# Attention stages and two gated eight-expert feed-forward layers

A Trainium2 kernel in raw Bass, and a series of changes to it. Each change is traced through the code, then its result is given.

Each engine runs its own instruction queue inside a block, and semaphore counts order the queues against one another. In `experts` the work is 32 items, eight experts times `NCH` = 4 column chunks of `CH` = 512, with weights and gates in slots by expert parity and `hraw`, `hH`, `hL` and `yg` in slots by item parity. The tensor queue computes `up` and `down` on operands split into a high and a low part, the scalar queue applies Gelu or Silu and rounds into `hH`, and the vector queue forms `hL`, the gated product `yg` and the running sum `acc`. The gpsimd queue forms the low weights `wL`, and the sync queue loads weights and gates and, in layer 1, stores the output. Constants such as `FREE_Y` and `FREE_ACC` are added to the semaphores at the start, so that waits on the first, not yet existing predecessors pass.

## The inputs

The reference program's inputs, by name, type and shape:

~~~text
x: float32 [8, 128, 16, 16]
L0_conv_Wq: float32 [16, 128]
L0_conv_bq: float32 [16]
L0_conv_Wk: float32 [16, 128]
L0_conv_bk: float32 [16]
L0_conv_Wv: float32 [128, 128]
L0_conv_bv: float32 [128]
L0_conv_gamma: float32 [1]
L0_conv_Wf: float32 [128, 128]
L0_conv_bn_w: float32 [128]
L0_conv_bn_b: float32 [128]
L0_conv_bn_mean: float32 [128]
L0_conv_bn_var: float32 [128]
L1_conv_Wq: float32 [64, 128]
L1_conv_bq: float32 [64]
L1_conv_Wk: float32 [64, 128]
L1_conv_bk: float32 [64]
L1_conv_Wv: float32 [128, 128]
L1_conv_bv: float32 [128]
L1_conv_Ws: float32 [16, 128]
L1_conv_bs: float32 [16]
L1_conv_We: float32 [16, 128]
L1_conv_be: float32 [16]
L2_attn_Wq: float32 [128, 128]
L2_attn_bq: float32 [128]
L2_attn_Wk: float32 [128, 128]
L2_attn_bk: float32 [128]
L2_attn_Wv: float32 [128, 128]
L2_attn_bv: float32 [128]
L2_attn_Wo: float32 [128, 128]
L2_attn_bo: float32 [128]
L2_ffn_gate_w: float32 [128, 8]
L2_ffn_gate_b: float32 [8]
L2_ffn_w1: float32 [8, 128, 512]
L2_ffn_b1: float32 [8, 512]
L2_ffn_w2: float32 [8, 512, 128]
L2_ffn_b2: float32 [8, 128]
L3_attn_Wq: float32 [128, 128]
L3_attn_Wkv: float32 [128, 256]
L3_attn_Wo: float32 [128, 128]
L3_attn_bo: float32 [128]
L3_ffn_router_w: float32 [128, 8]
L3_ffn_w1: float32 [8, 128, 256]
L3_ffn_w2: float32 [8, 256, 128]
L3_ffn_w3: float32 [8, 128, 256]
~~~

## The kernel

This version passes the check below. Parts that the changes do not touch are left out, as marked.

~~~python
from contextlib import ExitStack
import numpy as np
import concourse.bass as bass
from concourse import mybir
F32 = mybir.dt.float32
F32R = mybir.dt.float32r
BF16 = mybir.dt.bfloat16
ALU = mybir.AluOpType
ACT = mybir.ActivationFunctionType
AX = mybir.AxisListType
P = 128
B = 8
N = 256
S = N // P
T = B * N
H, DH = 8, 16
KD = 16
QK1 = 64
E = 8
TOPK = 2
F2 = 512
F3 = 256
CH = 512
NCH = T // CH
BLK = B * P
FREE_W = 2
FREE_ACC = 2
FREE_H = 3
FREE_Y = NCH + 1
BN_EPS = 1e-5
LN_EPS = 1e-5
PACK = [
# ... lines 33 to 40 left out
AT = {}
# ... lines 42 to 45 left out
NPACK = _at
class Chain:
    def __init__(self, engine, sem):
        self.engine, self.sem, self.base, self.n, self.total = engine, sem, None, 0, 0
    def done(self, ins):
        ins.then_inc(self.sem, 1)
        self.n += 1
        return ins
    def wait(self):
        if self.base is None:
            self.engine.wait_ge(self.sem, self.total + self.n)
        else:
            self.engine.wait_ge(self.sem, self.base + self.n)
    def loop(self, i, per):
        self.total += self.n
# ... lines 61 to 65 left out
def build(nc, a, out):
    ctx = ExitStack()
    with ctx:
        def sb(name, shape, dt=F32):
            return ctx.enter_context(nc.sbuf_tensor(name, shape, dt))
        def sem(name):
            return ctx.enter_context(nc.semaphore(name))
        ps = ctx.enter_context(nc.psum_tensor("ps", [P, 8, CH], F32))
        def psb(bank):
            return ps[:, bank, :].bitcast(BF16)
        w = sb("w", [P, NPACK])
        def wc(name, lo=0, hi=None, rows=P):
            x, y = AT[name]
            return w[0:rows, x + lo:(y if hi is None else x + hi)]
# ... lines 80 to 92 left out
        gd = nc.dram_tensor("gates_scratch", [2, E, T], F32, kind="Internal").ap()
# ... lines 94 to 96 left out
        def own(name, shape, dt=F32):
            return room.enter_context(nc.sbuf_tensor(name, shape, dt))
# ... lines 99 to 132 left out
        def bank(p, k):
            return ps[:, 4 * p + k, :]
        def banks(p, lo, hi):
            return ps[:, 4 * p + lo:4 * p + hi, :]
        @block.sync
        def _(sp):
            early = AT["bias1"][1]
            sp.dma_start(w[:, 0:early], a["pack"][:, 0:early]).then_inc(s_w, 16)
            def images_in(p, i):
                sp.dma_start(xs[:, p, :].rearrange("c (b n) -> c b n", b=2),
                             a["x"][bass.ds(2 * i, 2)].rearrange("b c n -> c b n")).then_inc(m[f"xs{p}"], 16)
            images_in(0, 0)
            images_in(1, 1)
            sp.dma_start(w[:, early:], a["pack"][:, early:]).then_inc(s_w2, 16)
            for p in range(2):
                sp.wait_ge(m["fp"], p + 1)
                images_in(p, 2 + p)
        @block.gpsimd
        def _(pool):
            chp.engine = pool
            chp.done(pool.memset(halfs[:], -0.5))
            pool.wait_ge(s_w, 16)
            chp.done(pool.tensor_scalar(bn_s[:], wc("bn_var"), BN_EPS, None, ALU.add))
            chp.wait()
            chp.done(pool.tensor_tensor(bn_inv[:], bn_s[:], halfs[:, 0:1], ALU.pow))
            chp.wait()
            pool.tensor_tensor(bn_s[:], wc("bn_w"), bn_inv[:], ALU.mult).then_inc(s_set_p, 1)
            pool.wait_ge(s_w2, 16)
            for dst, plain, swapped in ((wb2, "Wqkv2", "Wqk2r"), (bb2, "bqkv2", "bqk2r")):
                for i, (c_, s_) in enumerate((("cosq", "sinq"), ("cosk", "sink"))):
                    def heads(name):
                        return wc(name, i * P, (i + 1) * P).rearrange("p (h d) -> p h d", h=H)[:, None].to_broadcast([P, B, H, DH])
                    def angle(name):
                        return wc(name).rearrange("p (b d) -> p b d", b=B)[:, :, None].to_broadcast([P, B, H, DH])
                    o = dst[:, :, i * P:(i + 1) * P].rearrange("p b (h d) -> p b h d", h=H)
                    turned = rtmp[:].rearrange("p b (h d) -> p b h d", h=H)
                    chp.done(pool.tensor_tensor(o, heads(plain), angle(c_), ALU.mult))
                    chp.done(pool.tensor_tensor(turned, heads(swapped), angle(s_), ALU.mult))
                    chp.wait()
                    chp.done(pool.tensor_tensor(o, o, turned, ALU.add))
                    chp.wait()
            chp.done(pool.tensor_copy(bb2[:, :, 2 * P:], wc("bqkv2", 2 * P, 3 * P)[:, None].to_broadcast([P, B, P])))
            chp.wait()
            pool.memset(acc[:], 0.0).then_inc(s_rot, 1)
        @block.tensor
        def _(pe):
# ... lines 179 to 246 left out
        def _(act):
            act.wait_ge(s_set_v, 3)
            act.preload_act_table(ACT.Exp)
            def values(p, i):
                act.wait_ge(m["vtp"], i + 1)
                act.activation(vT0[:, p], bank(p, 2).rearrange("p (a b) -> p a b", a=4), ACT.Copy).then_inc(m["vt0"], 1)
            def exponentials(p, i):
                act.wait_ge(m["nm"], i + 1)
                for c in range(4):
                    act.activation(A0[:, p, c, :], bank(p, c // 2)[:, (c % 2) * N:(c % 2 + 1) * N], ACT.Exp,
                                   bias=nm0[:, p, c:c + 1], accum_out=sm0[:, p, c:c + 1]).then_inc(m["ex"], 1)
            def copy(p, i):
                act.wait_ge(m["atp"], 2 * i + 1)
                act.activation(AT0[:, p, 0:2, :], bank(p, 2).rearrange("p (a b) -> p a b", a=2), ACT.Copy).then_inc(m["at0a"], 1)
            def norm_relu(p, i):
                act.wait_ge(m["fp"], i + 1)
                act.activation(x1[:, p, :], bank(p, 0), ACT.Relu, bias=bn_t[:], scale=bn_s[:]).then_inc(m["x1"], 1)
            def keys1(p, i):
                act.wait_ge(m["kep"], i + 1)
                act.activation(ke1[:, p, :], bank(p, 0)[0:KD], ACT.Identity, bias=wc("be1", rows=KD)).then_inc(m["ke"], 1)
            def gate_exp(p, i):
                act.wait_ge(m["z"], i + 1)
                act.activation(g1[:, p, :], g1[:, p, :], ACT.Exp, scale=-1.0 / QK1).then_inc(m["ez"], 1)
            def exponentials1(p, i):
                act.wait_ge(m["nm1"], i + 1)
                for b in range(2):
                    act.activation(a1[:, p, b, :], bank(p, 1)[:, b * KD:(b + 1) * KD], ACT.Exp, bias=nm1[:, p, b:b + 1],
                                   accum_out=sm1[:, p, b:b + 1]).then_inc(m["ex1"], 1)
            with act.Fori(0, 2) as j:
                in_step((values, exponentials, copy, norm_relu, gate_exp, keys1, exponentials1), j)
        @block.vector
        def _(dve):
# ... lines 279 to 295 left out
            def normalise(p, i):
                dve.wait_ge(m["ex"], 4 * i + 4)
                chv.done(dve.reciprocal(sm0[:, p, :], sm0[:, p, :]))
                chv.wait()
# ... lines 300 to 347 left out
        def ln_moments(dve, ch, halves, images=range(B)):
            for s in halves:
                for b in images:
                    k = dve.bn_stats(stats[:, s, b, :], t[:, s, b, :])
            ch.done(k)
            ch.wait()
            for s in halves:
                for b in images:
                    k = dve.bn_aggr(mv[:, s, b, :], stats[:, s, b, :])
            ch.done(k)
# ... lines 358 to 360 left out
        def ln_pool(pool, n, s):
            pool.wait_ge(ln["var"], S * n + s + 1)
            pool.tensor_tensor(rstd[:, s, :], var[:, s, :], halfs[:], ALU.pow).then_inc(ln["rst"], 1)
# ... lines 364 to 373 left out
        def flat(banks):
            return banks.rearrange("p a b -> p (a b)")
# ... lines 376 to 380 left out
        def ln_copies(act, n, transposed, done):
            for s in range(S):
                act.wait_ge(transposed, s + 1)
                act.activation(lnT[:, s, :], flat(ps[:, 2 * s:2 * s + 2, :]), ACT.Copy).then_inc(done, 1)
        m2 = {n: sem("at2_" + n) for n in "ltp lt qp qkv ep e pn pp pd red pred otp ot op done tbo".split()}
        block2 = room.enter_context(nc.Block())
        OTB2, FB2 = (0, 4), (2, 6)
        POOLS, PES = (1, 3, 4, 6, 7), (0, 2, 5)
# ... lines 389 to 392 left out
        def multiplied(engine, s, q, out):
            return engine.tensor_tensor(out, qkv[:, s, :, P:2 * P], qkv[:, s, q, 0:P][:, None].to_broadcast([P, B, P]), ALU.mult)
# ... lines 395 to 398 left out
        def _(pool):
            for s in range(S):
                ln_pool(pool, 0, s)
            used = []
            for s in range(S):
                for which, (product, ready, count) in enumerate(((multiplied, "qkv", 2), (weighted, "pn", 1))):
                    pool.wait_ge(m2[ready], count * (s + 1))
                    for q in POOLS:
                        if len(used) >= 2:
                            pool.wait_ge(m2["red"], red_after(*used[-2]))
                        product(pool, s, q, prp[:, len(used) % 2]).then_inc(m2["pp"], 1)
                        used.append((s, which, q))
                    if s == 0 and which == 0:
                        add_bias(pool, 0, "bo2", m2["tbo"])
            ln_pool(pool, 1, 0)
        @block2.scalar
        def _(act):
            act.preload_act_table(ACT.Exp)
            ln_copies(act, 0, m2["ltp"], m2["lt"])
            for s in range(S):
                act.wait_ge(m2["ep"], s + 1)
                act.activation(sc2[:, s], sc2[:, s], ACT.Exp).then_inc(m2["e"], 1)
                act.wait_ge(m2["otp"], s + 1)
                act.activation(oT2[:, s, :], flat(ps[:, OTB2[s]:OTB2[s] + 2, :]), ACT.Copy).then_inc(m2["ot"], 1)
        @block2.tensor
        def _(pe):
            for s in range(S):
                ln_transposes(pe, 0, m2["ltp"], s)
            pe.wait_ge(s_rot, 1)
            for s in range(S):
                for g in range(2):
                    if s == 0:
                        pe.wait_ge(m2["lt"], 2 if g else 1)
                    else:
                        pe.wait_ge(m2["qkv"], g + 1)
                    for b in range(4):
                        i = 4 * g + b
                        lhsT, o = lnT[:, s, i * P:(i + 1) * P], ps[:, 4 * (1 - g) + b, :]
                        pe.matmul(o[:, 0:2 * P], lhsT, wb2[:, i, :], start=True, stop=True)
                        x = pe.matmul(o[:, 2 * P:3 * P], lhsT, wc("Wqkv2", 2 * P, 3 * P), start=True, stop=True)
                    x.then_inc(m2["qp"], 1)
            pe.wait_ge(m2["qkv"], 4)
            for s in range(S):
                for i, q in enumerate(PES):
                    pe.wait_ge(m2["pd"], len(PES) * s + i + 1)
                    o = ps[:, OTB2[s] + q // 4, (q % 4) * P:(q % 4 + 1) * P]
                    for k in range(B):
                        x = pe.matmul(o, prd[:, i % 2, k, :], ident, start=k == 0, stop=k == B - 1)
                    x.then_inc(m2["pred"], 1)
                pe.wait_ge(m2["red"], red_after(s, 1, B - 1))
                for q in range(B):
                    if q not in PES:
                        x = pe.transpose(ps[:, OTB2[s] + q // 4, (q % 4) * P:(q % 4 + 1) * P], o2[:, s, q, :], ident)
                x.then_inc(m2["otp"], 1)
                pe.wait_ge(m2["ot"], s + 1)
                for b in range(B):
                    x = pe.matmul(ps[:, FB2[s] + b // 4, (b % 4) * P:(b % 4 + 1) * P], oT2[:, s, b * P:(b + 1) * P], wc("Wo2"),
                                  start=True, stop=True)
                x.then_inc(m2["op"], 1)
        @block2.vector
        def _(dve):
# ... lines 460 to 466 left out
            def rounds2(s, which, product, total):
                for q in range(B):
# ... lines 469 to 479 left out
                    else:
                        if own_sums:
                            dve.wait_ge(m2["red"], own_sums[-1])
                        if which == 0 and s:
                            dve.wait_ge(m2["pred"], len(PES))
                        chv.done(product(dve, s, q, prd[:, 0]))
                        chv.wait()
                        total(s, q, prd[:, 0]).then_inc(m2["red"], 1)
                        own_sums.append(red_after(s, which, q))
            def over_width(s, q, src):
                return dve.tensor_reduce(sc2[:, s, q], src.rearrange("p k (h d) -> p k h d", h=H), AX.X, ALU.add)
            def over_images(s, q, src):
                return dve.tensor_reduce(o2[:, s, q], src.rearrange("p k e -> p e k"), AX.X, ALU.add)
            def centre(s):
                dve.wait_ge(m2["red"], red_after(s, 0, B - 1))
# ... lines 495 to 534 left out
            add(1)
        gs = {n: sem("gate_" + n) for n in "ltp lt xl lgp ep e g gp gT st".split()}
        def gate_feature_major(xT, s):
            return xT[:].rearrange("p (b s n) -> p b s n", b=B, s=S)[:, :, s, :]
        def experts(layer, w_in, n_up, hid, gate_w, gate_b):
            hc = hid // P
            wcols = (n_up + 1) * hid
            n_bias = hc + 1 if layer == 0 else 0
            room.close()
            R = S * B
# ... lines 545 to 549 left out
            wraw = own(f"wraw_{layer}", [P, 2, wcols + n_bias])
            wH = own(f"wH_{layer}", [P, 2, wcols], F32R)
            wL = own(f"wL_{layer}", [P, 2, wcols], F32R)
            bias = own(f"bias_{layer}", [P, 2, hc + 1])
            G = own(f"G_{layer}", [P, 2, T])
            hraw = own(f"hraw_{layer}", [P, 2, hc, CH])
            hH = own(f"hH_{layer}", [P, 2, hc, CH], F32R)
            hL = own(f"hL_{layer}", [P, 2, hc, CH], F32R)
            yg = own(f"yg_{layer}", [P, 2, CH])
            def rounds(engine):
                for k in range(2 * NCH):
                    yield 0, k, False
                with engine.Fori(1, E // 2 - 1) as j:
                    for k in range(2 * NCH):
                        yield j, k, False
                for k in range(2 * NCH):
                    yield E // 2 - 1, k, True
            z = {n: sem(f"ex{layer}_" + n) for n in "split wH hp act hm hH hl yp yg acc".split()}
            zw = [[sem(f"ex{layer}_{n}{p}") for n in ("w", "ga", "gb")] for p in range(2)]
            fin = {n: sem(f"fin{layer}_" + n) for n in "tp done st".split()}
            nn = 1 + 2 * layer
            blk = room.enter_context(nc.Block())
            @blk.sync
            def _(sp):
                def weights(j, p):
                    sp.wait_ge(z["split"], 2 * j + p + 1)
                    sp.dma_start(wraw[:, p, :], w_in[bass.ds(2 * j + p, 1)].rearrange("e p n -> p (e n)")).then_inc(zw[p][0], 16)
                def gates(j, p):
                    e = 2 * j + p
                    sp.wait_ge(z["yg"], NCH * e + 1)
                    for a_half in range(2):
                        c = slice(a_half * T // 2, (a_half + 1) * T // 2)
                        sp.dma_start(G[:, p, c], gd[layer][bass.ds(e, 1), c].to_broadcast([P, T // 2])).then_inc(zw[p][1 + a_half], 16)
                weights(0, 0)
                weights(0, 1)
                for s in range(S):
                    sp.wait_ge(gs["gT"], S * layer + s + 1)
                    sp.dma_start(gd[layer].rearrange("e (b s n) -> e b s n", b=B, s=S)[:, :, s, :],
                                 gT[:, s, :].rearrange("e (b n) -> e b n", b=B)).then_inc(gs["st"], 16)
                sp.wait_ge(gs["st"], 16 * S * (layer + 1))
                gates(0, 0)
                gates(0, 1)
                with sp.Fori(1, E // 2) as j:
                    for p in range(2):
                        weights(j, p)
                        gates(j, p)
                if layer == 1:
                    for c in range(NCH):
                        sp.wait_ge(z["acc"], (E - 1) * NCH + c + 1 + FREE_ACC)
                        sp.dma_start(out.rearrange("b c n -> c b n")[:, 2 * c:2 * c + 2, :],
                                     acc[:, c * CH:(c + 1) * CH].rearrange("c (b n) -> c b n", b=2)).then_inc(fin["st"], 16)
                    sp.wait_ge(fin["st"], 16 * NCH)
            @blk.gpsimd
            def _(pool):
                pool.sem_inc(z["split"], FREE_W)
                chp.engine = pool
                chp.done(pool.memset(cmp[:], 0.0))
                for s in range(S):
                    if layer == 1 or s == 1:
                        ln_pool(pool, nn, s)
                def lower(j, p):
                    pool.wait_ge(z["wH"], 2 * j + p + 1)
                    pool.tensor_tensor(wL[:, p, 0:wcols], wraw[:, p, 0:wcols], wH[:, p, 0:wcols].bitcast(F32), ALU.subtract).then_inc(z["split"], 1)
                lower(0, 0)
                with pool.Fori(0, E // 2 - 1) as j:
                    lower(j, 1)
                    lower(j + 1, 0)
                lower(E // 2 - 1, 1)
            @blk.scalar
            def _(act):
                act.preload_act_table(ACT.Exp)
                if layer == 1:
                    for c in range(NCH):
                        act.wait_ge(fin["tp"], c + 1)
                        act.activation(acc[:, c * CH:(c + 1) * CH], ps[:, 4 + c, :], ACT.Copy).then_inc(fin["done"], 1)
                for s in range(S):
                    act.wait_ge(gs["ltp"], S * layer + s + 1)
                    act.activation(lnT[:, s, :], flat(ps[:, 2 * s:2 * s + 2, :]), ACT.Copy).then_inc(gs["lt"], 1)
                act.wait_ge(gs["ep"], layer + 1)
                act.activation(pg[:], lg[:], ACT.Exp).then_inc(gs["e"], 1)
                act.preload_act_table(ACT.Gelu if layer == 0 else ACT.Silu)
                for j, k, last in rounds(act):
                    item = 2 * NCH * j + k
                    act.wait_ge(z["hl"], 2 * (item - 1) + FREE_H)
                    def high(g):
                        if g == 0:
                            act.wait_ge(z["yp"], item - 1 + FREE_Y)
                        act.wait_ge(z["act"], item * hc + 2 * g + 2)
                        act.activation(hH[:, k % 2, 2 * g:2 * g + 2, :], hraw[:, k % 2, 2 * g:2 * g + 2, :], ACT.Copy).then_inc(z["hH"], 1)
                    for h in range(hc):
                        act.wait_ge(z["hp"], item * hc + h + 1)
                        if layer == 0:
                            act.activation(hraw[:, k % 2, h, :], ps[:, h, :], ACT.Gelu,
                                           bias=bias[:, k // NCH, h:h + 1]).then_inc(z["act"], 1)
                            if h >= 2:
                                high(h - 2)
                        else:
                            act.activation(hraw[:, k % 2, h, :], ps[:, 2 * h, :], ACT.Silu).then_inc(z["act"], 1)
                    if layer == 1:
                        act.wait_ge(z["yp"], item - 1 + FREE_Y)
                        for h in range(hc):
                            act.wait_ge(z["hm"], item * hc + h + 1)
                            act.activation(hH[:, k % 2, h, :], hraw[:, k % 2, h, :], ACT.Copy).then_inc(z["hH"], 1)
                    if isinstance(j, int) and item == 0:
                        for s in range(S):
                            act.wait_ge(gs["gp"], S * layer + s + 1)
                            act.activation(gT[:, s, :].rearrange("p (a b) -> p a b", a=2), ps[0:E, 4 + 2 * s:6 + 2 * s, :], ACT.Copy).then_inc(gs["gT"], 1)
            @blk.tensor
            def _(pe):
                if layer == 1:
                    for c in range(NCH):
                        for i in range(4):
                            x = pe.transpose(ps[:, 4 + c, i * P:(i + 1) * P], t[:, i % 2, 2 * c + i // 2, :], ident)
                        x.then_inc(fin["tp"], 1)
                LGB = 6
                for s in range(S):
                    ln_transposes(pe, nn, gs["ltp"], s)
                    if layer == 1 and s == 0:
                        pe.wait_ge(fin["done"], NCH)
                    if layer == 0 or s == 1:
                        for g in ((s,) if layer == 0 else range(S)):
                            pe.wait_ge(gs["lt"], S * layer + g + 1)
                            for b in range(B):
# ... lines 673 to 681 left out
                pe.wait_ge(gs["xl"], S * (layer + 1))
                pe.sem_inc(z["yp"], FREE_Y)
                def up(j, k):
                    item, p = 2 * NCH * j + k, k // NCH % 2
                    xa, xb = xH[:, (k % NCH) * CH:(k % NCH + 1) * CH], xL[:, (k % NCH) * CH:(k % NCH + 1) * CH]
                    if k % NCH == 0:
                        pe.wait_ge(z["split"], 2 * j + k // NCH + 1 + FREE_W)
                    for h in range(hc):
                        if not (isinstance(item, int) and item == 0):
                            pe.wait_ge(z["act"] if layer == 0 else z["hm"], (item - 1) * hc + h + 1)
                        for u in range(n_up):
                            at = u * hid + h * P
                            o = ps[:, n_up * h + u, :]
                            pe.matmul(o, wH[:, p, at:at + P], xa, start=True, stop=False)
                            pe.matmul(o, wH[:, p, at:at + P], xb, start=False, stop=False)
                            x = pe.matmul(o, wL[:, p, at:at + P], xa, start=False, stop=True)
                        x.then_inc(z["hp"], 1)
                def down(j, k):
                    item, p = 2 * NCH * j + k, k // NCH
                    if isinstance(j, int) and item == 0:
                        pe.wait_ge(gs["gT"], S * (layer + 1))
                    pe.wait_ge(z["yg"], item - 1 + FREE_Y)
                    pe.wait_ge(z["hl"], 2 * (item + 1) + FREE_H)
                    for h in range(hc):
                        at = n_up * hid + h * P
                        o = ps[:, 4 + k % 2, :]
                        pe.matmul(o, wH[:, p, at:at + P], hH[:, k % 2, h, :], start=h == 0, stop=False)
                        pe.matmul(o, wH[:, p, at:at + P], hL[:, k % 2, h, :], start=False, stop=False)
                        x = pe.matmul(o, wL[:, p, at:at + P], hH[:, k % 2, h, :], start=False, stop=h == hc - 1)
                    x.then_inc(z["yp"], 1)
                def sums_transposed(c):
                    pe.wait_ge(z["acc"], (E - 1) * NCH + c + 1 + FREE_ACC)
                    if c >= 2:
                        pe.wait_ge(fin["done"], c - 1)
                    for i in range(4):
                        x = pe.transpose(ps[:, 6 + c % 2, i * P:(i + 1) * P], acc[:, c * CH + i * P:c * CH + (i + 1) * P], ident)
                    x.then_inc(fin["tp"], 1)
                up(0, 0)
                gates_transposed()
                for j, k, last in rounds(pe):
                    if not (last and k == 2 * NCH - 1):
                        up(j, k + 1)
                    down(j, k)
                    if layer == 0 and last and k >= NCH + 2:
                        sums_transposed(k - NCH - 2)
                if layer == 0:
                    sums_transposed(NCH - 2)
                    sums_transposed(NCH - 1)
            @blk.vector
            def _(dve):
                chv.engine = dve
                half = hc // 2
                def upper(j, p):
                    dve.wait_ge(zw[p][0], 16 * (j + 1))
                    if not isinstance(j, int) or j > 0:
                        dve.wait_ge(z["yp"], NCH * (2 * j + p - 1) + FREE_Y)
                    if layer == 0:
                        dve.tensor_copy(bias[:, p, :], wraw[:, p, wcols:])
                    dve.tensor_copy(wH[:, p, 0:wcols], wraw[:, p, 0:wcols]).then_inc(z["wH"], 1)
                dve.sem_inc(z["hl"], FREE_H)
                dve.sem_inc(z["yg"], FREE_Y)
                dve.sem_inc(z["acc"], FREE_ACC)
                halves = (0, 1) if layer == 1 else (1,)
                for s in halves:
                    ln_moments(dve, chv, [s])
                    ln_variance(dve, chv, s)
                for s in halves:
                    ln_apply(dve, nn, s)
                upper(0, 0)
                for s in range(S):
                    dve.wait_ge(gs["lt"], S * layer + s + 1)
                    lnv = lnT[:, s, :].rearrange("p (b n) -> p b n", b=B)
                    chv.done(dve.tensor_copy(gate_feature_major(xH, s), lnv))
                    chv.wait()
                    dve.tensor_tensor(gate_feature_major(xL, s), lnv, gate_feature_major(xH, s).bitcast(F32), ALU.subtract).then_inc(gs["xl"], 1)
                dve.wait_ge(gs["lgp"], layer + 1)
                lgb = ps[:, 6, 0:R * E].rearrange("p (r e) -> p r e", r=R)
                if gate_b is None:
                    chv.done(dve.tensor_copy(lg[:], lgb))
                else:
                    chv.done(dve.tensor_tensor(lg[:], lgb, wc(gate_b)[:, None].to_broadcast([P, R, E]), ALU.add))
                chv.wait()
# ... lines 764 to 785 left out
                if layer == 0:
                    k.then_inc(gs["g"], 1)
                else:
                    chv.done(k)
                    chv.wait()
                    chv.done(dve.tensor_reduce(gmx[:], lg[:], AX.X, ALU.add))
                    chv.wait()
                    chv.done(dve.reciprocal(gmx[:], gmx[:]))
                    chv.wait()
                    dve.tensor_tensor(lg[:], lg[:], gmx[:, :, None].to_broadcast([P, R, E]), ALU.mult).then_inc(gs["g"], 1)
                def add_sums(c):
                    dve.wait_ge(fin["tp"], c + 1)
                    tc = t[:, :, 2 * c:2 * c + 2, :].rearrange("p s b c -> p b s c")
                    dve.tensor_tensor(tc, tc, ps[:, 6 + c % 2, :].rearrange("p (b s c) -> p b s c", b=2, s=2), ALU.add).then_inc(fin["done"], 1)
                def moments_of_sums(c):
                    dve.wait_ge(fin["done"], c + 1)
                    ln_moments(dve, chv, range(S), (2 * c, 2 * c + 1))
                def gated(j, k):
                    item, p, c = 2 * NCH * j + k, k // NCH, k % NCH
                    dve.wait_ge(z["yp"], item + 1 + FREE_Y)
                    if c % 2 == 0:
                        dve.wait_ge(zw[p][1 + c // 2], 16 * (j + 1))
                    dve.wait_ge(z["acc"], item - 1 + FREE_ACC)
                    gsl = G[:, p, c * CH:(c + 1) * CH]
                    if layer == 0:
                        dve.scalar_tensor_tensor(yg[:, k % 2, :], ps[:, 4 + k % 2, :], bias[:, p, hc:hc + 1],
                                                 gsl, ALU.add, ALU.mult).then_inc(z["yg"], 1)
                    else:
                        dve.tensor_tensor(yg[:, k % 2, :], ps[:, 4 + k % 2, :], gsl, ALU.mult).then_inc(z["yg"], 1)
                def added(j, k):
                    item, c = 2 * NCH * j + k, k % NCH
                    ac = acc[:, c * CH:(c + 1) * CH]
                    dve.wait_ge(z["yg"], item + 1 + FREE_Y)
                    dve.tensor_tensor(ac, ac, yg[:, k % 2, :], ALU.add).then_inc(z["acc"], 1)
                def before(step, j, k):
                    if k > 0:
                        step(j, k - 1)
                    elif not (isinstance(j, int) and j == 0):
                        step(j - 1, 2 * NCH - 1)
                dve.wait_ge(s_rot if layer == 0 else fin["done"], 1 if layer == 0 else NCH)
                for j, k, last in rounds(dve):
                    item = 2 * NCH * j + k
                    if layer == 1:
                        for h in range(hc):
                            dve.wait_ge(z["act"], item * hc + h + 1)
                            dve.tensor_tensor(hraw[:, k % 2, h, :], hraw[:, k % 2, h, :], ps[:, 2 * h + 1, :], ALU.mult).then_inc(z["hm"], 1)
                    if layer == 1:
                        before(gated, j, k)
                    for g in range(2):
                        src, hi = hraw[:, k % 2, g * half:(g + 1) * half, :], hH[:, k % 2, g * half:(g + 1) * half, :]
                        dve.wait_ge(z["hH"], 2 * item + g + 1)
                        dve.tensor_tensor(hL[:, k % 2, g * half:(g + 1) * half, :], src, hi.bitcast(F32), ALU.subtract).then_inc(z["hl"], 1)
                    if layer == 0:
                        before(gated, j, k)
                    before(added, j, k)
                    if k == 1:
                        upper(j, 1)
                    if k == NCH + 1 and not last:
                        upper(j + 1, 0)
                    if layer == 0 and last and k == 2 * NCH - 1:
                        add_sums(0)
                        moments_of_sums(0)
                gated(E // 2 - 1, 2 * NCH - 1)
                added(E // 2 - 1, 2 * NCH - 1)
                if layer == 0:
                    for c in range(1, NCH):
                        add_sums(c)
                        moments_of_sums(c)
                    for s in range(S):
                        ln_variance(dve, chv, s)
        experts(0, a["ex2"], 1, F2, "gate2", "gateb2")
        room.close()
        wq3H, wq3L = own("wq3H", [P, 2 * P], F32R), own("wq3L", [P, 2 * P], F32R)
        wk3H, wk3L = own("wk3H", [P, 2 * P], F32R), own("wk3L", [P, 2 * P], F32R)
        wv3H, wv3L = own("wv3H", [P, P], F32R), own("wv3L", [P, P], F32R)
        wo3 = own("wo3", [P, 3, P], BF16)
        wtmp = own("wtmp", [P, P])
        q3H, q3L = own("q3H", [P, 2, N], F32R), own("q3L", [P, 2, N], F32R)
        k3H, k3S = own("k3H", [P, 2, N], F32R), own("k3S", [P, 2, N], F32R)
# ... lines 865 to 873 left out
        oT3 = own("oT3", [P, N], BF16)
        m3 = {n: sem("at3_" + n) for n in
              "wh wl wr wo ltp lt xl vp vb vr v2 v prj pru prl sp sb sub ex p tp pt op o otp ot fp done tbo".split()}
        block4 = room.enter_context(nc.Block())
        QKB, TB, SB, OB = 0, 1, 2, 6
        def images(engine, step, around=None):
            for g in range(4):
                step(0, g, True)
            with engine.Fori(1, B - 2) as b:
                if around:
                    around(b)
                for g in range(4):
                    step(b, g, False)
            if around:
                around(None)
            for b in (B - 2, B - 1):
                for g in range(4):
                    step(b, g, False)
        def there(b, g):
            return not isinstance(b, int) or b < B
        def fragment(b, g, n):
            return b + (g + n) // 4, (g + n) % 4 // 2, (g + n) % 2
        def ahead(b, g, n):
            return (b, g + n) if g + n < 4 else (b + 1, g + n - 4)
        def by_head(x):
            return x.rearrange("p s (h d) -> p s h d", h=H)
        @block4.gpsimd
        def _(pool):
            for s in range(S):
                ln_pool(pool, 2, s)
            for i, (name, wh, wl) in enumerate((("Wq3", wq3H, wq3L), ("Wk3", wk3H, wk3L), ("Wv3", wv3H, wv3L))):
                pool.wait_ge(m3["wh"], i + 1)
                pool.tensor_tensor(wl[:], wc(name), wh[:].bitcast(F32), ALU.subtract).then_inc(m3["wl"], 1)
            pool.wait_ge(m3["wh"], 4)
            pool.tensor_tensor(wtmp[:], wc("Wo3"), wo3[:, 0], ALU.subtract).then_inc(m3["wr"], 1)
            pool.wait_ge(m3["wr"], 1)
            pool.wait_ge(m3["wh"], 5)
            pool.tensor_tensor(wo3[:, 2], wtmp[:], wo3[:, 1], ALU.subtract).then_inc(m3["wo"], 1)
            add_bias(pool, 2, "bo3", m3["tbo"])
            for b in range(B):
                pool.wait_ge(m3["v2"], b + 1)
                pool.tensor_tensor(vp3[:, b, :, :, 2, :], by_head(v3r[:, b % 2]), vp3[:, b, :, :, 1, :], ALU.subtract).then_inc(m3["v"], 1)
        @block4.scalar
        def _(act):
            act.preload_act_table(ACT.Exp)
            for name, wh in (("Wq3", wq3H[:]), ("Wk3", wk3H[:]), ("Wv3", wv3H[:]), ("Wo3", wo3[:, 0])):
                act.activation(wh, wc(name), ACT.Copy).then_inc(m3["wh"], 1)
            ln_copies(act, 2, m3["ltp"], m3["lt"])
            act.wait_ge(m3["wr"], 1)
            act.activation(wo3[:, 1], wtmp[:], ACT.Copy).then_inc(m3["wh"], 1)
            def upper(b, g, part, bank=QKB):
                act.wait_ge(m3["prj"], 4 * b + 2 * g + part + 1)
                dst, scale = ((q3H, DH ** -0.5), (k3H, 1.0))[part]
                act.activation(dst[:, g, :], ps[:, bank, part * N:(part + 1) * N], ACT.Copy, scale=scale).then_inc(m3["pru"], 1)
            def rounded(b, g):
                i = 4 * b + g
                act.wait_ge(m3["sp"], i + 1)
                if not (isinstance(b, int) and i < 2):
                    act.wait_ge(m3["ex"], 4 * (i - 1))
                act.activation(s3[:, g % 2], ps[:, SB + 2 * (g % 2):SB + 2 * (g % 2) + 2, :].rearrange("p a (s n) -> p (a s) n", s=2), ACT.Copy).then_inc(m3["sb"], 1)
            def exponentials(b, g):
                i = 4 * b + g
                act.wait_ge(m3["sub"], 4 * i + 4)
                if not (isinstance(b, int) and i < 2):
                    act.wait_ge(m3["tp"], i - 1)
                for r in range(4):
                    act.activation(p3[:, g % 2, r, :], s3[:, g % 2, r, :], ACT.Exp, accum_out=sm3[:, g, r:r + 1]).then_inc(m3["ex"], 1)
            def evacuate(b, g):
                i = 4 * b + g
                act.wait_ge(m3["tp"], i + 1)
                if not (isinstance(b, int) and i < 2):
                    act.wait_ge(m3["op"], i - 1)
                act.activation(pT3[:, g % 2].rearrange("p h k n -> p (h k n)"), psb(TB), ACT.Copy).then_inc(m3["pt"], 1)
            for n in range(4):
                upper(*fragment(0, 0, n), bank=n)
            for b in range(B):
                act.wait_ge(m3["vp"], b + 1)
                act.activation(vp3[:, b, :, :, 0, :], by_head(ps[:, 4 + b % 4, 0:N].rearrange("p (s c) -> p s c", s=S)),
                               ACT.Copy).then_inc(m3["vb"], 1)
            rounded(0, 0)
            rounded(0, 1)
            upper(*fragment(0, 0, 4))
            exponentials(0, 0)
            def step(b, g, first):
                if there(*ahead(b, g, 2)):
                    rounded(*ahead(b, g, 2))
                if not (first and g == 0):
                    evacuate(*((b, g - 1) if g else (b - 1, 3)))
                if there(*fragment(b, g, 5)[:2]):
                    upper(*fragment(b, g, 5))
                if there(*ahead(b, g, 1)):
                    exponentials(*ahead(b, g, 1))
            images(act, step)
            evacuate(B - 1, 3)
        @block4.tensor
        def _(pe):
# ... lines 970 to 984 left out
            def scores(b, g):
# ... lines 986 to 990 left out
                for h in (2 * g, 2 * g + 1):
                    r, q = 32 * (h % 4), h // 4
                    for s in range(S):
                        o = ps[:, SB + 2 * (g % 2) + h % 2, s * N:(s + 1) * N]
                        pe.matmul(o, q3H[r:r + 32, q, s * P:(s + 1) * P], k3S[r:r + 32, q, :], start=True, stop=False)
                        x = pe.matmul(o, q3L[r:r + 32, q, s * P:(s + 1) * P], k3S[r:r + 32, q, :], start=False, stop=True)
                x.then_inc(m3["sp"], 1)
            def transposed(b, g):
                i = 4 * b + g
# ... lines 1000 to 1002 left out
                if g in (1, 2) and not (isinstance(b, int) and b == 0):
                    pe.wait_ge(m3["ot" if g == 1 else "done"], b)
                for h in range(2):
                    for kt in range(S):
# ... lines 1007 to 1051 left out
            pe.wait_ge(m3["v"], B)
            def step(b, g, first):
                if there(*ahead(b, g, 3)):
                    scores(*ahead(b, g, 3))
                if not (first and g == 0):
                    values(*((b, g - 1) if g else (b - 1, 3)))
                if g == 1 and not first:
                    out_transposed(b - 1)
                if g == 2 and not first:
                    final(b - 1)
                transposed(b, g)
                if there(*fragment(b, g, 6)[:2]):
                    project(*fragment(b, g, 6))
# ... lines 1065 to 1069 left out
        def _(dve):
# ... lines 1071 to 1073 left out
            for s in range(S):
# ... lines 1075 to 1078 left out
                dve.tensor_tensor(gate_feature_major(xL, s), lnv, gate_feature_major(xH, s).bitcast(F32), ALU.subtract).then_inc(m3["xl"], 1)
            def lower(b, g, part, bank=QKB):
                dve.wait_ge(m3["pru"], 4 * b + 2 * g + part + 1)
                src = ps[:, bank, part * N:(part + 1) * N]
                if part == 0:
                    x = dve.scalar_tensor_tensor(q3L[:, g, :], src, DH ** -0.5, q3H[:, g, :].bitcast(F32), ALU.mult, ALU.subtract)
                else:
                    x = dve.scalar_tensor_tensor(k3S[:, g, :], k3H[:, g, :].bitcast(F32), wc("kmask"), src, ALU.mult, ALU.add)
                x.then_inc(m3["prl"], 1)
# ... lines 1088 to 1093 left out
            def normalise(b, g):
                dve.wait_ge(m3["ex"], 4 * (4 * b + g) + 4)
                chv.done(dve.tensor_copy(smb3[:, g, :], sm3[:, g, :]))
                chv.wait()
# ... lines 1098 to 1130 left out
            lower(*fragment(0, 0, 4))
            def step(b, g, first):
                if there(*ahead(b, g, 1)):
                    centre(*ahead(b, g, 1))
                normalise(b, g)
                if there(*fragment(b, g, 5)[:2]):
                    lower(*fragment(b, g, 5))
                if g == 0 and not first:
                    gather(b - 1)
                if g == 1 and not first:
                    copy_out(b - 1)
                if g == 2 and not first:
                    add(b - 1)
# ... lines 1144 to 1155 left out
def _layout(inp):
    def rows(v):
        return np.tile(np.asarray(v).reshape(1, -1), (P, 1))
# ... lines 1159 to 1164 left out
    def slots(x):
        return np.repeat(x.reshape(P, H, 1, DH), 2, axis=2).reshape(P, 2 * H * DH)
# ... lines 1167 to 1189 left out
    def down(x, hid):
        return x.reshape(E, hid // P, P, P).transpose(0, 2, 1, 3).reshape(E, P, hid)
# ... lines 1192 to 1195 left out
def kernel(**inputs):
# ... lines 1197 to 1200 left out
    args = {k: nc.dram_tensor(f"in_{k}", v.shape, mybir.dt.from_np(v.dtype), kind="ExternalInput").ap() for k, v in arrays.items()}
    out = nc.dram_tensor("out", (B, P, N), F32, kind="ExternalOutput").ap()
# ... lines 1203 to 1206 left out
~~~

## The check

Each version is built for the chip and then run in the instruction-level simulator with its race detector on. The run must end, and the outputs must be finite and agree with the reference within bounds. A version can fail by a data race (a PSUM bank conflict among them), a semaphore race, a deadlock, NaN or inf, wrong values, a read of memory that it has not written, or a refusal by the build. The simulator fills memory that was never written with NaN and refuses most reads of bytes that still belong to an earlier tile.

## Change 1, to the kernel above

~~~diff
--- before.py
+++ after.py
@@ -564,7 +564,7 @@
                         yield j, k, False
                 for k in range(2 * NCH):
                     yield E // 2 - 1, k, True
-            z = {n: sem(f"ex{layer}_" + n) for n in "split wH hp act hm hH hl yp yg acc".split()}
+            z = {n: sem(f"ex{layer}_" + n) for n in "split wH hp act hm hH hl yp yg acc0 acc1".split()}
             zw = [[sem(f"ex{layer}_{n}{p}") for n in ("w", "ga", "gb")] for p in range(2)]
             fin = {n: sem(f"fin{layer}_" + n) for n in "tp done st".split()}
             nn = 1 + 2 * layer
@@ -595,7 +595,7 @@
                         gates(j, p)
                 if layer == 1:
                     for c in range(NCH):
-                        sp.wait_ge(z["acc"], (E - 1) * NCH + c + 1 + FREE_ACC)
+                        sp.wait_ge(z[f"acc{c % 2}"], 16 * (((E - 1) * NCH + c) // 2) + 16)
                         sp.dma_start(out.rearrange("b c n -> c b n")[:, 2 * c:2 * c + 2, :],
                                      acc[:, c * CH:(c + 1) * CH].rearrange("c (b n) -> c b n", b=2)).then_inc(fin["st"], 16)
                     sp.wait_ge(fin["st"], 16 * NCH)
@@ -611,10 +611,16 @@
                     pool.wait_ge(z["wH"], 2 * j + p + 1)
                     pool.tensor_tensor(wL[:, p, 0:wcols], wraw[:, p, 0:wcols], wH[:, p, 0:wcols].bitcast(F32), ALU.subtract).then_inc(z["split"], 1)
                 lower(0, 0)
-                with pool.Fori(0, E // 2 - 1) as j:
-                    lower(j, 1)
-                    lower(j + 1, 0)
-                lower(E // 2 - 1, 1)
+                pool.wait_ge(s_rot if layer == 0 else fin["done"], 1 if layer == 0 else NCH)
+                for e in range(E):
+                    for c in range(NCH):
+                        item = NCH * e + c
+                        pool.wait_ge(z["yg"], item + 1 + FREE_Y)
+                        if item >= 2:
+                            pool.wait_ge(z[f"acc{c % 2}"], 16 * (item // 2))
+                        pool.dma_start(acc[:, c * CH:(c + 1) * CH], yg[:, c % 2, :], accum_op=ALU.add).then_inc(z[f"acc{c % 2}"], 16)
+                        if c == 1 and e + 1 < E:
+                            lower((e + 1) // 2, (e + 1) % 2)
             @blk.scalar
             def _(act):
                 act.preload_act_table(ACT.Exp)
@@ -710,7 +716,7 @@
                         x = pe.matmul(o, wL[:, p, at:at + P], hH[:, k % 2, h, :], start=False, stop=h == hc - 1)
                     x.then_inc(z["yp"], 1)
                 def sums_transposed(c):
-                    pe.wait_ge(z["acc"], (E - 1) * NCH + c + 1 + FREE_ACC)
+                    pe.wait_ge(z[f"acc{c % 2}"], 16 * (((E - 1) * NCH + c) // 2) + 16)
                     if c >= 2:
                         pe.wait_ge(fin["done"], c - 1)
                     for i in range(4):
@@ -735,12 +741,12 @@
                     dve.wait_ge(zw[p][0], 16 * (j + 1))
                     if not isinstance(j, int) or j > 0:
                         dve.wait_ge(z["yp"], NCH * (2 * j + p - 1) + FREE_Y)
+                        dve.wait_ge(z["yg"], NCH * (2 * j + p - 1) + FREE_Y)
                     if layer == 0:
                         dve.tensor_copy(bias[:, p, :], wraw[:, p, wcols:])
                     dve.tensor_copy(wH[:, p, 0:wcols], wraw[:, p, 0:wcols]).then_inc(z["wH"], 1)
                 dve.sem_inc(z["hl"], FREE_H)
                 dve.sem_inc(z["yg"], FREE_Y)
-                dve.sem_inc(z["acc"], FREE_ACC)
                 halves = (0, 1) if layer == 1 else (1,)
                 for s in halves:
                     ln_moments(dve, chv, [s])
@@ -805,24 +811,19 @@
                     dve.wait_ge(z["yp"], item + 1 + FREE_Y)
                     if c % 2 == 0:
                         dve.wait_ge(zw[p][1 + c // 2], 16 * (j + 1))
-                    dve.wait_ge(z["acc"], item - 1 + FREE_ACC)
+                    if not (isinstance(j, int) and item < 2):
+                        dve.wait_ge(z[f"acc{k % 2}"], 16 * NCH * j + 16 * (k // 2))
                     gsl = G[:, p, c * CH:(c + 1) * CH]
                     if layer == 0:
                         dve.scalar_tensor_tensor(yg[:, k % 2, :], ps[:, 4 + k % 2, :], bias[:, p, hc:hc + 1],
                                                  gsl, ALU.add, ALU.mult).then_inc(z["yg"], 1)
                     else:
                         dve.tensor_tensor(yg[:, k % 2, :], ps[:, 4 + k % 2, :], gsl, ALU.mult).then_inc(z["yg"], 1)
-                def added(j, k):
-                    item, c = 2 * NCH * j + k, k % NCH
-                    ac = acc[:, c * CH:(c + 1) * CH]
-                    dve.wait_ge(z["yg"], item + 1 + FREE_Y)
-                    dve.tensor_tensor(ac, ac, yg[:, k % 2, :], ALU.add).then_inc(z["acc"], 1)
                 def before(step, j, k):
                     if k > 0:
                         step(j, k - 1)
                     elif not (isinstance(j, int) and j == 0):
                         step(j - 1, 2 * NCH - 1)
-                dve.wait_ge(s_rot if layer == 0 else fin["done"], 1 if layer == 0 else NCH)
                 for j, k, last in rounds(dve):
                     item = 2 * NCH * j + k
                     if layer == 1:
@@ -837,7 +838,6 @@
                         dve.tensor_tensor(hL[:, k % 2, g * half:(g + 1) * half, :], src, hi.bitcast(F32), ALU.subtract).then_inc(z["hl"], 1)
                     if layer == 0:
                         before(gated, j, k)
-                    before(added, j, k)
                     if k == 1:
                         upper(j, 1)
                     if k == NCH + 1 and not last:
@@ -846,7 +846,6 @@
                         add_sums(0)
                         moments_of_sums(0)
                 gated(E // 2 - 1, 2 * NCH - 1)
-                added(E // 2 - 1, 2 * NCH - 1)
                 if layer == 0:
                     for c in range(1, NCH):
                         add_sums(c)
~~~

The additions into `acc` move from the vector queue to accumulating DMAs issued by the gpsimd queue, counted by parity on `acc0` and `acc1`, with `lower` interleaved among them. Two things are to be checked: whether each accumulating DMA starts only after the previous one on the same `acc` chunk has landed, and whether `gated` overwrites a `yg` slot only after the DMA reading it has finished.

Each accumulating DMA raises `acc0` or `acc1` by 16, chosen by `c % 2`. Before item n the gpsimd queue waits for `16 * (item // 2)`, and exactly n // 2 earlier items share its parity: item 6 waits for 48, from items 0, 2 and 4. The Trainium skill's DMA page says only a DMA's full 16 means landed, and here each semaphore has at most one DMA in flight. Chunk `c` was last added to by item n − 4, of the same parity, so that sum has landed.

`gated` writes `yg[:, k % 2, :]`, last read by item n − 2's DMA. With n = 8j + k, its threshold `16 * NCH * j + 16 * (k // 2)` is 16 · (n // 2), which counts item n − 2. Items 0 and 1 have no predecessor.

Removing `added` also removes a wait on `z["yg"]` from the vector queue. `upper` for expert x ≥ 2 now waits there for 4(x − 1) + 5, which is 4x − 4 products. They include item 4x − 5, the last reader of that `bias` slot.

Verdict: it passes the check.

Result: the version passed the check.

## Change 2, to the kernel above

~~~diff
--- before.py
+++ after.py
@@ -607,14 +607,21 @@
                 for s in range(S):
                     if layer == 1 or s == 1:
                         ln_pool(pool, nn, s)
+                pool.sem_inc(z["acc"], FREE_ACC)
                 def lower(j, p):
                     pool.wait_ge(z["wH"], 2 * j + p + 1)
                     pool.tensor_tensor(wL[:, p, 0:wcols], wraw[:, p, 0:wcols], wH[:, p, 0:wcols].bitcast(F32), ALU.subtract).then_inc(z["split"], 1)
                 lower(0, 0)
-                with pool.Fori(0, E // 2 - 1) as j:
-                    lower(j, 1)
-                    lower(j + 1, 0)
-                lower(E // 2 - 1, 1)
+                if layer == 1:
+                    pool.wait_ge(fin["done"], NCH)
+                for j, k, last in rounds(pool):
+                    if k == 1:
+                        lower(j, 1)
+                    if k == NCH + 1 and not last:
+                        lower(j + 1, 0)
+                    c = k % NCH
+                    pool.wait_ge(z["yg"], 2 * NCH * j + k + 1 + FREE_Y)
+                    pool.tensor_tensor(acc[:, c * CH:(c + 1) * CH], acc[:, c * CH:(c + 1) * CH], yg[:, k % 2, :], ALU.add).then_inc(z["acc"], 1)
             @blk.scalar
             def _(act):
                 act.preload_act_table(ACT.Exp)
@@ -641,8 +648,6 @@
                         if layer == 0:
                             act.activation(hraw[:, k % 2, h, :], ps[:, h, :], ACT.Gelu,
                                            bias=bias[:, k // NCH, h:h + 1]).then_inc(z["act"], 1)
-                            if h >= 2:
-                                high(h - 2)
                         else:
                             act.activation(hraw[:, k % 2, h, :], ps[:, 2 * h, :], ACT.Silu).then_inc(z["act"], 1)
                     if layer == 1:
@@ -740,7 +745,6 @@
                     dve.tensor_copy(wH[:, p, 0:wcols], wraw[:, p, 0:wcols]).then_inc(z["wH"], 1)
                 dve.sem_inc(z["hl"], FREE_H)
                 dve.sem_inc(z["yg"], FREE_Y)
-                dve.sem_inc(z["acc"], FREE_ACC)
                 halves = (0, 1) if layer == 1 else (1,)
                 for s in halves:
                     ln_moments(dve, chv, [s])
@@ -812,17 +816,11 @@
                                                  gsl, ALU.add, ALU.mult).then_inc(z["yg"], 1)
                     else:
                         dve.tensor_tensor(yg[:, k % 2, :], ps[:, 4 + k % 2, :], gsl, ALU.mult).then_inc(z["yg"], 1)
-                def added(j, k):
-                    item, c = 2 * NCH * j + k, k % NCH
-                    ac = acc[:, c * CH:(c + 1) * CH]
-                    dve.wait_ge(z["yg"], item + 1 + FREE_Y)
-                    dve.tensor_tensor(ac, ac, yg[:, k % 2, :], ALU.add).then_inc(z["acc"], 1)
-                def before(step, j, k):
+                def gated_before(j, k):
                     if k > 0:
-                        step(j, k - 1)
+                        gated(j, k - 1)
                     elif not (isinstance(j, int) and j == 0):
-                        step(j - 1, 2 * NCH - 1)
-                dve.wait_ge(s_rot if layer == 0 else fin["done"], 1 if layer == 0 else NCH)
+                        gated(j - 1, 2 * NCH - 1)
                 for j, k, last in rounds(dve):
                     item = 2 * NCH * j + k
                     if layer == 1:
@@ -830,14 +828,18 @@
                             dve.wait_ge(z["act"], item * hc + h + 1)
                             dve.tensor_tensor(hraw[:, k % 2, h, :], hraw[:, k % 2, h, :], ps[:, 2 * h + 1, :], ALU.mult).then_inc(z["hm"], 1)
                     if layer == 1:
-                        before(gated, j, k)
+                        gated_before(j, k)
                     for g in range(2):
                         src, hi = hraw[:, k % 2, g * half:(g + 1) * half, :], hH[:, k % 2, g * half:(g + 1) * half, :]
+                        if layer == 0:
+                            dve.wait_ge(z["act"], item * hc + (g + 1) * half)
+                            if g == 0:
+                                dve.wait_ge(z["yp"], item - 1 + FREE_Y)
+                            dve.tensor_copy(hi, src).then_inc(z["hH"], 1)
                         dve.wait_ge(z["hH"], 2 * item + g + 1)
                         dve.tensor_tensor(hL[:, k % 2, g * half:(g + 1) * half, :], src, hi.bitcast(F32), ALU.subtract).then_inc(z["hl"], 1)
                     if layer == 0:
-                        before(gated, j, k)
-                    before(added, j, k)
+                        gated_before(j, k)
                     if k == 1:
                         upper(j, 1)
                     if k == NCH + 1 and not last:
@@ -846,7 +848,6 @@
                         add_sums(0)
                         moments_of_sums(0)
                 gated(E // 2 - 1, 2 * NCH - 1)
-                added(E // 2 - 1, 2 * NCH - 1)
                 if layer == 0:
                     for c in range(1, NCH):
                         add_sums(c)
~~~

The additions into `acc` move to the gpsimd queue, interleaved with `lower`, and in layer 0 the rounding into `hH` moves from the scalar to the vector queue. Two things are to be checked: whether the vector queue's remaining waits order `gated`'s read of `bias` before `upper` rewrites it, and whether the gpsimd queue's waits on `wH` and `yg` can always be met in their new order.

In layer 0, `upper` for expert x ≥ 2 runs in round 4x − 3 and rewrites `bias[:, p]`, last read by `gated` on item 4x − 5 in round 4x − 4. Round 4x − 3 first issues `dve.tensor_copy(hi, src).then_inc(z["hH"], 1)` twice and waits for `2 * item + g + 1`, up to 8x − 4, which includes both copies. The Trainium skill's PSUM page calls VectorE's queue strict FIFO, so the product issued ahead of those copies has finished before `upper` writes. Layer 1 copies no bias.

The gpsimd queue adds item 4x − 4, runs `lower` for expert x, then adds item 4x − 3. That `lower` needs `upper` in vector round 4x − 3, behind `gated` on item 4x − 4, whose `z["acc"]` threshold 4x − 3 is the initial 2 plus 4x − 5 additions, all ahead of `lower`. The tensor queue needs this `lower` only in `up` of item 4x, behind `down` of item 4x − 2. Each addition n needs `gated` on n, which asks for additions only through n − 2. Each of these waits looks backwards, so no circle forms.

Verdict: it passes the check.

Result: the version passed the check.

## Change 3, on top of change 1

~~~diff
--- before.py
+++ after.py
@@ -741,7 +741,6 @@
                     dve.wait_ge(zw[p][0], 16 * (j + 1))
                     if not isinstance(j, int) or j > 0:
                         dve.wait_ge(z["yp"], NCH * (2 * j + p - 1) + FREE_Y)
-                        dve.wait_ge(z["yg"], NCH * (2 * j + p - 1) + FREE_Y)
                     if layer == 0:
                         dve.tensor_copy(bias[:, p, :], wraw[:, p, wcols:])
                     dve.tensor_copy(wH[:, p, 0:wcols], wraw[:, p, 0:wcols]).then_inc(z["wH"], 1)
~~~

The wait on `z["yg"]` is removed from `upper`, leaving its waits on `zw[p][0]` and `z["yp"]`. Two things are to be checked: whether the `z["yp"]` wait still keeps `wH[:, p]` from being rewritten before the matmuls that read it finish, and whether the remaining waits order `gated`'s last read of `bias[:, p]` before `upper` rewrites it in layer 0.

`z["yp"]` starts at `FREE_Y` = 5 and gains one per `down`. For expert x ≥ 2, `upper` waits for 4(x − 1) + 5, so `down` has finished for items 0 to 4x − 5. Item 4x − 5 is the last of expert x − 2, the slot's previous owner, and the Trainium skill's TensorE page says matmuls complete in program order. The reads of `wH[:, p]` are therefore over.

In layer 0, `gated` on item 3 reads `bias[:, 0]` in round 4, and `upper(1, 0)` rewrites it in round 5, behind `gated` on item 4. That `gated` waits for `yp` 10, hence for `down` of item 4, which needed `hl` 13: the `hL` subtraction just ahead of item 3's product. The same `down` needed `yg` 8, products 0 to 2 only. The `acc0` wait for 32 covers items 0 and 2, while item 3 counts on `acc1`. `upper`'s own `yp` wait of 9 covers `down` through item 3.

No wait that the vector queue passes before the copy into `bias[:, 0]` observes item 3's product finishing, so that copy races with its read. On the chip the strict FIFO queue, with item 4's product in between, may still protect the value; the check requires observed completion.

Verdict: it fails with a data race.

Result: the version failed with a data race.

~~~text
RaceCondition: Single-core race (core 0)
WRITE(bias_0) without proper synchronization with prior op READ(bias_0) which is DVE instruction #270, but this WRITE is only synchronized with DVE instructions through #269.
Prior Instruction I-2624 : DVE TensorScalarPtr wait:S[ex0_acc1]>=16 out=[dt.float32@yg_0_set+512:[[1024, 128], [1, 512]]] in=[dt.float32@ps_set+2560:[[4096, 128], [1, 512]], dt.float32@bias_0_set+4:[[10, 128], [1, 1]], dt.float32@G_0_set+1536:[[4096, 128], [1, 512]]] op0=AluOpType.add reverse0=False op1=AluOpType.mult reverse1=False apply_transpose=False is_tensor_scalar_addr=False is_scalar_tensor_tensor=True is_tensor_tensor_scan=False negate_second_output=False  update:S[ex0_yg]++1
[cut]
~~~
